# A change to a kernel

A Trainium2 kernel in raw Bass. Each change is traced through the code before it is run; then its result is given, and at the end why.

## The inputs

From the reference program:

~~~python
kernel_name = 'mk_seq_preln_d2_jaxref_r8_10c911'
~~~

The reference program's inputs, by name, type and shape:

~~~text
L0_attn_x: float32 [16, 512, 128]
L0_attn_Wq: float32 [128, 128]
L0_attn_Wk: float32 [128, 128]
L0_attn_Wv: float32 [128, 128]
L0_ffn_w_gate: int32 [384, 128]
L0_ffn_w_up: int32 [384, 128]
L0_ffn_w_down: int32 [128, 384]
L1_attn_mask: int32 [2, 256]
L1_attn_Wq: float32 [128, 128]
L1_attn_Wk: float32 [128, 128]
L1_attn_Wv: float32 [128, 128]
L1_attn_gq: float32 [8]
L1_attn_bq: float32 [8]
L1_attn_gk: float32 [8]
L1_attn_bk: float32 [8]
L1_attn_Wo: float32 [128, 128]
L1_attn_bo: float32 [128]
L1_ffn_norm_w: float32 [128]
L1_ffn_router_w: float32 [128, 8]
L1_ffn_w1: float32 [8, 128, 256]
L1_ffn_w3: float32 [8, 128, 256]
L1_ffn_w2: float32 [8, 256, 128]
~~~

## The kernel

This version passes the check below. Parts that the changes do not touch are left out, as marked.

~~~python
from contextlib import ExitStack
import concourse.bass as bass
from concourse import mybir
F32 = mybir.dt.float32
BF16 = mybir.dt.bfloat16
I32 = mybir.dt.int32
U32 = mybir.dt.uint32
ALU = mybir.AluOpType
ACT = mybir.ActivationFunctionType
X_AXIS = mybir.AxisListType.X
P = 128
BATCHES, SEQ, DIM = 16, 512, 128
# ... lines 13 to 19 left out
EXPERTS, FF, LOOPS = 8, 256, 2
NEG = -1e30
RSQRT_SEED = float(0x5F3759DF)
def at_least(eng, sem, count, most=None):
    if isinstance(count, int):
# ... lines 25 to 29 left out
def within(v, end):
    return not isinstance(v, int) or 0 <= v < end
# ... lines 32 to 53 left out
def tile_of(t, i):
    return t[:, bass.ds(i, 1), :].rearrange("p a d -> p (a d)")
# ... lines 56 to 89 left out
def setup(nc, sems, x_dram, x, w, mats, ints, tri):
    with ExitStack() as ctx:
# ... lines 92 to 97 left out
        x_in, w_in, small_in, const, scaled, turned, taken = (
            sem(s) for s in ("x_in", "w_in", "small_in", "const", "scaled", "turned", "taken"))
# ... lines 100 to 103 left out
        def _(sp):
            for k, (_, src) in enumerate(mats):
                sp.dma_start(raw[:, k, :], src).then_inc(w_in, 16)
            for k, (_, src) in enumerate(ints):
                sp.dma_start(rawi[:, k, :], src).then_inc(w_in, 16)
# ... lines 109 to 136 left out
        def _(pe):
            pe.wait_ge(const, 2)
            pe.wait_ge(w_in, 16 * n_mats)
# ... lines 140 to 147 left out
        def _(dve):
            dve.wait_ge(w_in, 16 * n_mats)
# ... lines 150 to 154 left out
def attention(nc, tag, x, w, causal):
    scale = 1.0 if causal else float(DIM) ** -0.5
    with ExitStack() as ctx:
# ... lines 158 to 216 left out
        def run(eng, step):
            for n in range(-6, 8):
                step(n // 8, n % 8)
            with eng.Fori(1, STEPS // 8 - 1) as g:
                for r in range(8):
                    step(g, r)
            for n in range(STEPS - 8, STEPS + 5):
                step(n // 8, n % 8)
# ... lines 225 to 230 left out
        def _(pe):
            pe.wait_ge(zeroed, 2)
            def step(g, r):
# ... lines 234 to 352 left out
            run(pe, step)
        @block.scalar
        def _(act):
            act.wait_ge(zeroed, 2)
            def step(g, r):
# ... lines 358 to 372 left out
                for u in range(16):
# ... lines 374 to 385 left out
                    if within(n - 1, STEPS) and 6 <= u < 10:
                        j = u - 6
                        half = slice(64 * (j % 2), 64 * (j % 2) + 64)
                        at_least(act, t2_made, n)
                        last = act.activation(Q2[half, (r - 1) % 2, j, :], psT[half, j // 2, :], ACT.Copy)
# ... lines 391 to 421 left out
            run(act, step)
        @block.vector
        def _(dve):
# ... lines 425 to 430 left out
            def step(g, r):
# ... lines 432 to 544 left out
            run(dve, step)
        @block.gpsimd
        def _(pool):
# ... lines 548 to 556 left out
            def step(g, r):
# ... lines 558 to 603 left out
                if not causal and within(n - 4, STEPS):
                    at_least(pool, fin_chain, 2 * (n - 3))
                    xs = x[:, bass.ds(4 * (b - 1), TILES), 32 * qd:32 * qd + 32]
                    pool.tensor_tensor(xs, xs, ao[:, 1 - par, :, 32 * qd:32 * qd + 32], ALU.add).then_inc(x_added, 1)
                if causal and qd == 0 and within(b - 2, BATCHES):
                    at_least(pool, g_used, 2 * (b - 2) + 2)
                    xs = x[:, bass.ds(4 * (b - 2), TILES), :]
                    pool.tensor_tensor(xs, xs, proj[:, :, :], ALU.add).then_inc(x_added, 1)
            run(pool, step)
def swiglu_int(nc, x, w):
    CH = HIDDEN // P
    with ExitStack() as ctx:
# ... lines 616 to 629 left out
        def run(eng, step):
            for b in range(-2, 2):
                step(b // 2, b % 2)
            with eng.Fori(1, BATCHES // 2 - 1) as g:
                for r in range(2):
                    step(g, r)
            for b in range(BATCHES - 2, BATCHES + 1):
                step(b // 2, b % 2)
        block = ctx.enter_context(nc.Block())
        @block.tensor
        def _(pe):
            def step(g, r):
# ... lines 642 to 665 left out
            run(pe, step)
        @block.scalar
        def _(act):
            def step(g, r):
# ... lines 670 to 680 left out
            run(act, step)
        @block.vector
        def _(dve):
            def step(g, r):
# ... lines 685 to 689 left out
                for c in range(CH):
# ... lines 691 to 696 left out
                    if c == 1 and within(b - 1, BATCHES):
                        at_least(dve, d_made, b)
                        xs = x[:, bass.ds(4 * (b - 1), TILES), :]
                        dve.tensor_tensor(xs, xs, ps[:, D[1 - r], :].rearrange("p (t d) -> p t d", d=DIM), ALU.add)\
                           .then_inc(x_added, 1)
            run(dve, step)
def experts(nc, x, z, w, tri, ins, out):
    HB = BATCHES // 2
    HT = HB * TILES
    CAP = (HT + 1) * P
    SLOT_TILES = 2 * HT + EXPERTS
    ITERS = HB // 2
    IT = HT // ITERS
    TPI = SLOT_TILES // ITERS
    UNITS = 2 * LOOPS
    RING = 6
    LAG = 4
    assert TPI % RING == 0 and TPI % 2 == 0
    with ExitStack() as ctx:
# ... lines 716 to 720 left out
        rows_out = [nc.dram_tensor(f"rows_out{a}", [SLOT_TILES * P, DIM], F32, kind="Internal").ap() for a in range(2)]
# ... lines 722 to 726 left out
        w13 = sb("w13", [P, EXPERTS, 2 * FF], F32)
        w2 = sb("w2", [P, EXPERTS, FF // P, DIM], F32)
        xin = sb("xin", [P, RING, DIM], F32)
        xinT = sb("xinT", [P, 2, P], F32)
        sg = sb("sg", [P, 2, FF], F32)
        h = sb("h", [P, 3, FF], F32)
        hT = sb("hT", [P, 2, FF], F32)
        y = sb("y", [P, RING, DIM], F32)
        expert_of = sb("expert_of", [1, 2, SLOT_TILES], I32)
        row_of = sb("row_of", [1, 2, SLOT_TILES], I32)
        end_of = sb("end_of", [1, 2, EXPERTS], I32)
        keep_sel = sb("keep_sel", [P, 2, 2, HT, EXPERTS], F32)
        keep_w = sb("keep_w", [P, 2, 2, HT], F32)
        keep_at = sb("keep_at", [P, 2, 2, HT], F32)
        stats = sb("stats", [P, IT, 6], F32)
        mean, diff, m2, var, rstd, tmp, ms = (
            sb(name, [P, IT], F32) for name in ("mean", "diff", "m2", "var", "rstd", "rtmp", "ms"))
        yg = sb("yg", [P, 2, IT, DIM], F32)
        zn = sb("zn", [P, IT, DIM], F32)
        xn = sb("xn", [P, IT, DIM], F32)
        rows = sb("rows", [P, IT, DIM], F32)
        xnT = sb("xnT", [P, IT * P], F32)
        lg, sh, sh2, pr, key, at = (
            sb(name, [P, IT, EXPERTS], F32) for name in ("lg", "sh", "sh2", "pr", "key", "at"))
        mx, tot, both, best = (sb(name, [P, IT], F32) for name in ("mx", "tot", "both", "best"))
        second = sb("second", [P, IT], F32)
        e2 = sb("e2", [P, IT], F32)
        sel = sb("sel", [P, 2, IT, EXPERTS], F32)
        selb = sb("selb", [P, IT + 1, EXPERTS], BF16)
        prod = sb("prod", [P, 2, IT, EXPERTS], F32)
        val = sb("val", [P, 2, IT], F32)
        gval = sb("gval", [P, 2, IT], F32)
        cum = sb("cum", [P, IT + 1, EXPERTS], F32)
        run_sum = sb("run_sum", [P, EXPERTS], F32)
        atw = sb("atw", [P, 2, IT], F32)
        scat_idx = sb("scat_idx", [P, 2, IT], I32)
        gat_idx = sb("gat_idx", [P, 2, IT], I32)
        region = sb("region", [P, EXPERTS], F32)
        iota_i = sb("iota_i", [P, SLOT_TILES], I32)
        iota_f = sb("iota_f", [P, SLOT_TILES], F32)
        reg_i = sb("reg_i", [P, EXPERTS], I32)
        fall_i = sb("fall_i", [P, EXPERTS], I32)
        full = sb("full", [P, EXPERTS, HT], F32)
        ntiles = sb("ntiles", [P, EXPERTS], F32)
        base = sb("base", [P, EXPERTS], F32)
        last_t = sb("last_t", [P, EXPERTS], F32)
        pair = sb("pair", [P, EXPERTS, EXPERTS], F32)
        passed = sb("passed", [1, SLOT_TILES, EXPERTS], F32)
        shares = sb("shares", [1, SLOT_TILES, EXPERTS], F32)
        tab = sb("tab", [1, 4, SLOT_TILES], F32)
        move = sb("move", [P, EXPERTS], F32)
        moved = sb("moved", [P, 2 * HT, EXPERTS], F32)
        moved_by = sb("moved_by", [P, 2 * HT], F32)
        falling = sb("falling", [P, EXPERTS], F32)
        nought = sb("nought", [P, DIM], F32)
        spare = sb("spare", [P, 2], F32)
        upper = sb("upper", [P, P], BF16)
        ones = sb("ones", [P, P], BF16)
        const, w_in = sem("const"), sem("w_in")
        x_loaded = [sem(f"x_loaded{s}") for s in range(RING)]
        y_stored = [sem(f"y_stored{s}") for s in range(RING)]
        x_turned, x_copied = sem("x_turned"), sem("x_copied")
        gu_made, sg_ready, h_ready = sem("gu_made"), sem("sg_ready"), sem("h_ready")
        h_turned, h_copied = sem("h_turned"), sem("h_copied")
        y_made, y_ready = sem("y_made"), sem("y_ready")
        gather_go, scatter_go = sem("gather_go"), sem("scatter_go")
        gathered, scattered = sem("gathered"), sem("scattered")
        gat_ready, xn_ready, t_made, t_used = sem("gat_ready"), sem("xn_ready"), sem("t_made"), sem("t_used")
        r_made, shifted, exp_ready = sem("r_made"), sem("shifted"), sem("exp_ready")
        rows_ready = sem("rows_ready")
        second_ready, e2_ready = sem("second_ready"), sem("e2_ready")
        sel_ready, k_made, scat_ready = sem("sel_ready"), sem("k_made"), sem("scat_ready")
        tables, padded, x_done, out_done = sem("tables"), sem("padded"), sem("x_done"), sem("out_done")
        side_chain, table_chain = sem("side_chain"), sem("table_chain")
        def run(ph, eng, step):
            step(0)
            with eng.Fori(1, ITERS - 1) as j:
                step(j)
            step(ITERS - 1)
# ... lines 806 to 812 stand in the diff
        @block.sync
        def _(sp):
            sp.dma_start(w13[:, :, 0:FF], ins["L1_ffn_w1"].rearrange("e d f -> d e f")).then_inc(w_in, 16)
            sp.dma_start(w13[:, :, FF:2 * FF], ins["L1_ffn_w3"].rearrange("e d f -> d e f")).then_inc(w_in, 16)
            for e in range(EXPERTS):
                sp.dma_start(w2[:, e, :, :], ins["L1_ffn_w2"][e].rearrange("(c f) d -> f c d", f=P)).then_inc(w_in, 16)
            for u in range(UNITS):
                sp.wait_ge(tables, u + 1)
                for e in range(EXPERTS):
                    end = sp.value_load(end_of[0:1, u % 2, e:e + 1], min_val=CAP * e, max_val=CAP * e + HT * P)
                    sp.dma_start(rows_in[u % 2][bass.ds(end, P), :], nought[:, :]).then_inc(padded, 16)
                sp.wait_ge(padded, 16 * EXPERTS * (u + 1))
                sp.wait_ge(scattered, 16 * 2 * HT * (u + 1))
                def step(j):
                    for i in range(TPI):
                        n = SLOT_TILES * u + TPI * j + i
                        row = sp.value_load(row_of[0:1, u % 2, bass.ds(TPI * j + i, 1)],
                                            min_val=0, max_val=EXPERTS * CAP - P)
                        at_least(sp, x_turned, n - RING + 1)
                        sp.dma_start(xin[:, i % RING, :], rows_in[u % 2][bass.ds(row, P), :])\
                          .then_inc(x_loaded[i % RING], 16)
                run(u, sp, step)
# ... lines 835 to 866 stand in the diff
                        for c in range(FF // P):
                            mm = pe.matmul(ps[:, Y, 0:DIM], hT[:, i % 2, c * P:(c + 1) * P],
                                           w2[:, bass.ds(e, 1), c, :].rearrange("p a d -> p (a d)"),
                                           start=(c == 0), stop=(c == FF // P - 1))
                        mm.then_inc(y_made, 1)
                def step(j):
                    for i in range(TPI):
                        if 0 <= ph < UNITS:
                            tile(j, i)
                        for stage in stages(ph, j, i) if ph + 1 < UNITS else []:
                            q = ITERS * (ph + 1) + j
                            if stage == 11:
                                at_least(pe, xn_ready, q + 1)
                                at_least(pe, t_used, 2 * q)
                                for t in range(IT):
                                    mm = pe.transpose(psT[:, t * P:(t + 1) * P], xn[:, t, :], w["ident"][:, :])
                                    if t % 4 == 3:
                                        mm.then_inc(t_made, 1)
                            if stage == 12:
                                at_least(pe, t_used, 2 * q + 2)
                                at_least(pe, scat_ready, q)
                                for t in range(IT):
                                    mm = pe.matmul(psR[:, t, :], xnT[:, t * P:(t + 1) * P], w["router"][:, :],
                                                   start=True, stop=True)
                                mm.then_inc(r_made, 1)
                            if stage == 15:
                                at_least(pe, sel_ready, q + 1)
                                pe.matmul(psK, upper[:, :], selb[:, :, :], start=True, stop=False)
                                for t in range(IT):
                                    mm = pe.matmul(psK[:, t + 1:, :], ones[:, :],
# ... lines 897 to 933 stand in the diff
                            tile(j, i)
                        for stage in stages(ph, j, i) if ph + 1 < UNITS else []:
                            q = ITERS * (ph + 1) + j
                            if stage == 11:
                                at_least(act, r_made, q)
                                for a in range(2):
                                    at_least(act, t_made, 2 * q + a + 1)
                                    act.activation(xnT[:, 4 * P * a:4 * P * (a + 1)], ps[:, T + a, :], ACT.Copy,
                                                   scale=w["norm_w"][:, 0:1]).then_inc(t_used, 1)
                            if stage == 17:
                                at_least(act, scattered, 16 * 2 * IT * q)
                                act.activation(rows[:, :, :], xn[:, :, :], ACT.Copy).then_inc(rows_ready, 1)
                            if stage == 14:
                                at_least(act, shifted, q + 1)
                                act.activation(pr[:, :, :], sh[:, :, :], ACT.Exp).then_inc(exp_ready, 1)
                                at_least(act, second_ready, q + 1)
                                act.activation(e2[:, :], second[:, :], ACT.Exp).then_inc(e2_ready, 1)
                    if ph - 1 >= UNITS - 2:
                        store_out(ph - 1, j)
                def store_out(u, j):
                    n = HT * (u % 2) + IT * j
                    if not isinstance(n, int):
                        n = act.snap(n)
# ... lines 957 to 968 stand in the diff
            pool.iota(iota_i[:, :], [[1, SLOT_TILES]], base=0, channel_multiplier=0)
            pool.iota(reg_i[:, :], [[CAP, EXPERTS]], base=0, channel_multiplier=0)
            pool.iota(fall_i[:, :], [[-1, EXPERTS]], base=EXPERTS, channel_multiplier=0)
            pool.memset(nought[:, :], 0.0)
            pool.memset(upper[:, :], 1.0)
            pool.memset(ones[:, :], 1.0).then_inc(const, 1)
            pool.wait_ge(const, 1)
            pool.affine_select(out=upper[:, :], in_=upper[:, :], compare_op=ALU.is_gt, fill=0.0, base=0,
                               pattern=[[1, P]], channel_multiplier=-1).then_inc(const, 1)
            for ph in range(-1, UNITS + 1):
                if ph + 1 < UNITS and ph >= 1:
                    for s in range(RING):
                        pool.wait_ge(x_loaded[s], 16 * (SLOT_TILES // RING) * ph)
                if ph >= 1:
                    for s in range(RING):
                        pool.wait_ge(y_stored[s], 16 * (SLOT_TILES // RING) * ph)
                def gather(j):
                    m = ITERS * (ph - 1) + j
                    at_least(pool, gat_ready, m + 1)
                    at_least(pool, gather_go, m)
                    pool.tensor_tensor(spare[:, 0:1], nought[:, 0:1], nought[:, 0:1], ALU.add).then_inc(gather_go, 1)
                    for k in range(2):
                        for t in range(IT):
                            pool.indirect_dma_start(yg[:, k, t, :], None, rows_out[(ph - 1) % 2],
                                                    bass.IndirectOffsetOnAxis(ap=gat_idx[:, k, t:t + 1], axis=0))\
                                .then_inc(gathered, 16)
                def scatter(j):
                    q = ITERS * (ph + 1) + j
                    at_least(pool, rows_ready, q + 1)
                    at_least(pool, scat_ready, q + 1)
                    at_least(pool, scatter_go, q)
                    pool.tensor_tensor(spare[:, 1:2], nought[:, 0:1], nought[:, 0:1], ALU.add).then_inc(scatter_go, 1)
                    for k in range(2):
                        for t in range(IT):
                            pool.indirect_dma_start(rows_in[(ph + 1) % 2],
                                                    bass.IndirectOffsetOnAxis(ap=scat_idx[:, k, t:t + 1], axis=0),
                                                    rows[:, t, :], None).then_inc(scattered, 16)
                def step(j):
                    if ph >= 1 and not (isinstance(j, int) and j == ITERS - 1):
                        gather(j + 1)
                    if ph + 1 < UNITS:
                        scatter(j)
                if ph >= 1:
                    gather(0)
                run(ph, pool, step)
        @block.vector
        def _(dve):
            dve.wait_ge(const, 2)
            dve.tensor_copy(iota_f[:, :], iota_i[:, :])
            dve.tensor_copy(region[:, :], reg_i[:, :])
            dve.tensor_copy(falling[:, :], fall_i[:, :])
            dve.memset(selb[:, IT, :], 0.0)
            dve.memset(run_sum[:, :], 0.0).then_inc(const, 1)
            dve.wait_ge(const, 3)
            def side_links(ph):
                if ph + 1 >= UNITS:
                    return 2
                return (2 if ph >= 1 else LN_LINKS + 1) + MOMENT_LINKS + 2 + RSQRT_LINKS + 1 + 20
            for ph in range(-1, UNITS + 1):
# ... lines 1028 to 1049 stand in the diff
                def add_rows(c, j, k, t0):
                    for t in range(t0, t0 + IT // 2):
                        old = tile_of(z, HT * half + IT * j + t) if k == 0 else zn[:, t, :]
                        last = dve.scalar_tensor_tensor(zn[:, t, :], yg[:, k, t, :], gval[:, k, t:t + 1], old,
                                                        ALU.mult, ALU.add)
                    return last
                def bn(src):
                    for t in range(IT):
                        last = dve.bn_stats(stats[:, t, :], src(t))
                    return last
                def moments(c):
                    even, odd = stats[:, :, 1], stats[:, :, 4]
                    dve.tensor_tensor(mean[:, :], even, odd, ALU.add)
                    dve.tensor_tensor(m2[:, :], stats[:, :, 2], stats[:, :, 5], ALU.add)
                    c.link(dve.tensor_tensor(diff[:, :], even, odd, ALU.subtract))
                    dve.tensor_scalar(mean[:, :], mean[:, :], 0.5, None, ALU.mult)
                    dve.tensor_scalar(m2[:, :], m2[:, :], 1.0 / DIM, None, ALU.mult)
                    c.link(dve.scalar_tensor_tensor(diff[:, :], diff[:, :], 0.25, diff[:, :], ALU.mult, ALU.mult))
                    c.link(dve.tensor_tensor(var[:, :], m2[:, :], diff[:, :], ALU.add))
                def over(t):
                    return t[:, :].unsqueeze(2).to_broadcast([P, IT, EXPERTS])
                def each_tile(t, n=IT):
                    return t.unsqueeze(1).to_broadcast([P, n, EXPERTS])
                def choose(c, k, scores, top):
                    c.link(dve.tensor_tensor(key[:, :, :], scores, over(top), ALU.is_equal))
                    c.link(dve.tensor_tensor(key[:, :, :], key[:, :, :], each_tile(falling[:, :]), ALU.mult))
                    c.link(dve.tensor_reduce(best[:, :], key[:, :, :], X_AXIS, ALU.max))
                    c.link(dve.tensor_tensor(sel[:, k, :, :], key[:, :, :], over(best), ALU.is_equal))
                def side(c, j, stage):
                    q = ITERS * (ph + 1) + j
                    gathers, routes = ph >= 1, ph + 1 < UNITS
                    if gathers:
                        if stage == 0:
                            at_least(dve, gathered, 16 * 2 * IT * (ITERS * (ph - 1) + j + 1))
                            add_rows(c, j, 0, 0)
                        if stage == 1:
                            c.link(add_rows(c, j, 0, IT // 2))
                        if stage == 2:
                            add_rows(c, j, 1, 0)
# ... lines 1089 to 1095 stand in the diff
                            at_least(dve, x_done, ITERS * (ph - UNITS + 1) + j + 1)
                    else:
                        if stage == 0:
                            c.link(bn(lambda t: tile_of(x, HT * half + IT * j + t)))
                        if stage == 1:
                            moments(c)
                            c.link(dve.tensor_scalar(var[:, :], var[:, :], 1e-5, None, ALU.add))
                        if stage == 2:
                            rsqrt_seed(c, rstd[:, :], var[:, :])
                            c.link(newton(c, rstd[:, :], var[:, :], tmp[:, :]))
                        if stage == 3:
                            c.link(newton(c, rstd[:, :], var[:, :], tmp[:, :]))
                            c.link(newton(c, rstd[:, :], var[:, :], tmp[:, :]))
                        if stage == 4:
                            for t in range(IT):
                                last = dve.tensor_scalar(zn[:, t, :], tile_of(x, HT * half + IT * j + t),
                                                         mean[:, t:t + 1], rstd[:, t:t + 1], ALU.subtract, ALU.mult)
                            c.link(last)
                    if not routes:
                        return
                    if stage == 5:
                        c.link(bn(lambda t: zn[:, t, :]))
                    if stage == 6:
                        moments(c)
                        dve.tensor_tensor(ms[:, :], mean[:, :], mean[:, :], ALU.mult)
                        c.link(dve.tensor_copy(z[:, bass.ds(HT * half + IT * j, IT), :], zn[:, :, :]))
                    if stage == 7:
                        c.link(dve.scalar_tensor_tensor(var[:, :], var[:, :], 1e-6, ms[:, :], ALU.add, ALU.add))
                        rsqrt_seed(c, rstd[:, :], var[:, :])
                    if stage in (7, 8, 9):
                        c.link(newton(c, rstd[:, :], var[:, :], tmp[:, :]))
                    if stage in (9, 10):
                        if stage == 9:
                            at_least(dve, rows_ready, q)
                        for t in range(IT // 2 * (stage - 9), IT // 2 * (stage - 8)):
                            last = dve.tensor_scalar(xn[:, t, :], zn[:, t, :], rstd[:, t:t + 1], None, ALU.mult)
                        if stage == 10:
                            last.then_inc(xn_ready, 1)
                    if stage == 12:
                        at_least(dve, r_made, q + 1)
                        c.link(dve.tensor_copy(lg[:, :, :], psR))
                        c.link(dve.tensor_reduce(mx[:, :], lg[:, :, :], X_AXIS, ALU.max))
                        dve.tensor_tensor(sh[:, :, :], lg[:, :, :], over(mx), ALU.subtract).then_inc(shifted, 1)
                    if stage == 13:
                        choose(c, 0, lg[:, :, :], mx)
                        at_least(dve, shifted, q + 1)
                        c.link(dve.scalar_tensor_tensor(sh2[:, :, :], sel[:, 0, :, :], -3.4e38, sh[:, :, :],
                                                        ALU.mult, ALU.add))
                        dve.tensor_reduce(second[:, :], sh2[:, :, :], X_AXIS, ALU.max).then_inc(second_ready, 1)
                    if stage == 14:
                        at_least(dve, second_ready, q + 1)
                        choose(c, 1, sh2[:, :, :], second)
                        dve.tensor_tensor(selb[:, 0:IT, :], sel[:, 0, :, :], sel[:, 1, :, :], ALU.add)\
                            .then_inc(sel_ready, 1)
                    if stage == 15:
                        at_least(dve, exp_ready, q + 1)
                        c.link(dve.tensor_reduce(tot[:, :], pr[:, :, :], X_AXIS, ALU.add))
                        dve.tensor_copy(keep_sel[:, half, :, tiles_at(j), :].rearrange("p k t e -> p k (t e)"),
                                        sel[:, :, :, :].rearrange("p k t e -> p k (t e)"))
                        c.link(dve.reciprocal(val[:, 0, :], tot[:, :]))
                        at_least(dve, e2_ready, q + 1)
                        c.link(dve.tensor_tensor(val[:, 1, :], e2[:, :], val[:, 0, :], ALU.mult))
                        c.link(dve.scalar_tensor_tensor(both[:, :], val[:, 0, :], 1e-9, val[:, 1, :], ALU.add, ALU.add))
                    if stage == 16:
                        c.link(dve.reciprocal(both[:, :], both[:, :]))
                        dve.tensor_tensor(keep_w[:, half, :, tiles_at(j)], val[:, :, :],
                                          both[:, :].unsqueeze(1).to_broadcast([P, 2, IT]), ALU.mult)
                        at_least(dve, k_made, q + 1)
                        c.link(dve.tensor_tensor(cum[:, :, :], psK, each_tile(run_sum[:, :], IT + 1), ALU.add))
                        dve.tensor_copy(run_sum[:, :], cum[:, IT, :])
                        c.link(dve.tensor_tensor(at[:, :, :], cum[:, 0:IT, :], each_tile(region[:, :]), ALU.add))
                    if stage == 17:
                        c.link(dve.tensor_tensor(prod[:, :, :, :], sel[:, :, :, :],
                                                 at[:, :, :].unsqueeze(1).to_broadcast([P, 2, IT, EXPERTS]), ALU.mult))
                        c.link(dve.tensor_reduce(atw[:, :, :], prod[:, :, :, :], X_AXIS, ALU.add))
                        at_least(dve, scattered, 16 * 2 * IT * q)
                        dve.tensor_copy(scat_idx[:, :, :], atw[:, :, :])
                        dve.tensor_copy(keep_at[:, half, :, tiles_at(j)], atw[:, :, :]).then_inc(scat_ready, 1)
                        at_least(dve, scat_ready, q + 1)
                def make_tables(u):
                    par = u % 2
                    c = Chain(dve, table_chain, TABLE_LINKS * u)
                    count = run_sum[:, :]
                    def per(t, n, k=P):
                        return t.unsqueeze(1).to_broadcast([k, n, EXPERTS])
                    c.link(dve.tensor_scalar(full[:, :, :], iota_f[:, 0:HT].unsqueeze(1).to_broadcast([P, EXPERTS, HT]),
                                             float(P), None, ALU.mult))
                    c.link(dve.tensor_tensor(full[:, :, :], count.unsqueeze(2).to_broadcast([P, EXPERTS, HT]),
                                             full[:, :, :], ALU.is_gt))
                    c.link(dve.tensor_reduce(ntiles[:, :], full[:, :, :], X_AXIS, ALU.add))
                    c.link(dve.tensor_tensor(pair[:, :, :], tri[:, :, :], per(ntiles[:, :], EXPERTS), ALU.mult))
                    c.link(dve.tensor_reduce(base[:, :], pair[:, :, :], X_AXIS, ALU.add))
                    dve.scalar_tensor_tensor(move[:, :], base[:, :], float(P), region[:, :], ALU.mult, ALU.subtract)
                    c.link(dve.tensor_tensor(last_t[:, :], base[:, :], ntiles[:, :], ALU.add))
                    c.link(dve.tensor_tensor(passed[:, :, :], iota_f[0:1, :].unsqueeze(2).to_broadcast([1, SLOT_TILES, EXPERTS]),
                                             per(last_t[0:1, :], SLOT_TILES, 1), ALU.is_ge))
                    c.link(dve.tensor_tensor(shares[:, :, :], passed[:, :, :], per(ntiles[0:1, :], SLOT_TILES, 1), ALU.mult))
                    expert, before, live, row = (tab[:, k, :] for k in range(4))
                    dve.tensor_reduce(before, shares[:, :, :], X_AXIS, ALU.add)
                    c.link(dve.tensor_reduce(expert, passed[:, :, :], X_AXIS, ALU.add))
                    c.link(dve.tensor_tensor(before, iota_f[0:1, :], before, ALU.subtract))
                    dve.tensor_scalar(before, before, float(P), None, ALU.mult)
                    dve.tensor_scalar(live, expert, EXPERTS - 0.5, None, ALU.is_lt)
                    c.link(dve.tensor_scalar(row, expert, float(CAP), None, ALU.mult))
                    c.link(dve.tensor_tensor(row, row, before, ALU.add))
                    if u >= 2:
                        dve.wait_ge(y_made, SLOT_TILES * (u - 1))
                    dve.tensor_tensor(row_of[0:1, par, :], row, live, ALU.mult)
                    dve.tensor_tensor(end_of[0:1, par, :], count[0:1, :], region[0:1, :], ALU.add)
                    c.link(dve.tensor_tensor(expert_of[0:1, par, :], expert, live, ALU.mult))
                    keep = keep_sel[:, u % 2, :, :, :].rearrange("p k t e -> p (k t) e")
                    where = keep_at[:, u % 2, :, :].rearrange("p k t -> p (k t)")
                    c.link(dve.tensor_tensor(moved[:, :, :], keep, per(move[:, :], 2 * HT), ALU.mult))
                    c.link(dve.tensor_reduce(moved_by[:, :], moved[:, :, :], X_AXIS, ALU.add))
                    dve.memset(run_sum[:, :], 0.0)
                    dve.tensor_tensor(where, where, moved_by[:, :], ALU.add).then_inc(tables, 1)
                    dve.wait_ge(tables, u + 1)
                    assert c.n == TABLE_LINKS
                def step(j):
                    c = Chain(dve, side_chain, links_before + side_links(ph) * j)
                    for i in range(TPI):
                        if 0 <= ph < UNITS:
                            tile(j, i)
# ... lines 1219 to 1230 stand in the diff
    with ExitStack() as ctx:
        def sb(name, shape, dt):
            return ctx.enter_context(nc.sbuf_tensor(name, shape, dt))
        x = sb("x", [P, BATCHES * TILES, DIM], F32)
        w = {
            "ident": sb("ident", [P, P], F32), "identb": sb("identb", [P, P], BF16),
            "mask_qk": sb("mask_qk", [P, P], BF16), "mask_kq": sb("mask_kq", [P, P], BF16),
            "ffn_gate": sb("ffn_gate", [P, HIDDEN // P, P], F32), "ffn_up": sb("ffn_up", [P, HIDDEN // P, P], F32),
            "ffn_down": sb("ffn_down", [P, HIDDEN // P, P], F32),
            "gain": sb("gain", [P, 2, HD], F32), "offset": sb("offset", [P, 2, HD], F32),
            "bo": sb("bo", [P, DIM], F32), "norm_w": sb("norm_w", [P, 1], F32),
            "router": sb("router", [P, EXPERTS], F32),
        }
        tri = sb("tri", [P, EXPERTS, EXPERTS], F32)
        names = ("L0_attn_Wq", "L0_attn_Wk", "L0_attn_Wv", "L1_attn_Wq", "L1_attn_Wk", "L1_attn_Wv", "L1_attn_Wo")
        square = {s: sb(s + "T", [P, P], F32) for s in names}
        w["small"] = [
            (w["gain"][:, 0, :], ins["L1_attn_gq"].partition_broadcast(P)),
            (w["gain"][:, 1, :], ins["L1_attn_gk"].partition_broadcast(P)),
            (w["offset"][:, 0, :], ins["L1_attn_bq"].partition_broadcast(P)),
            (w["offset"][:, 1, :], ins["L1_attn_bk"].partition_broadcast(P)),
            (w["bo"][:, :], ins["L1_attn_bo"].partition_broadcast(P)),
            (w["norm_w"][:, :], ins["L1_ffn_norm_w"].rearrange("(d a) -> d a", a=1)),
            (w["router"][:, :], ins["L1_ffn_router_w"]),
        ]
        mats = [(square[s][:, :], ins[s]) for s in names]
        ints = []
        for c in range(HIDDEN // P):
            ints.append((w["ffn_gate"][:, c, :], ins["L0_ffn_w_gate"][c * P:(c + 1) * P, :]))
            ints.append((w["ffn_up"][:, c, :], ins["L0_ffn_w_up"][c * P:(c + 1) * P, :]))
            ints.append((w["ffn_down"][:, c, :], ins["L0_ffn_w_down"][:, c * P:(c + 1) * P]))
        rows = "b (t p) d -> p (b t) d"
        setup(nc, None, ins["L0_attn_x"].rearrange(rows, p=P), x, w, mats, ints, tri)
        layer0 = dict(w, wq=square["L0_attn_Wq"], wk=square["L0_attn_Wk"], wv=square["L0_attn_Wv"])
        attention(nc, "l0_", x, layer0, causal=False)
        swiglu_int(nc, x, w)
        layer1 = dict(w, wq=square["L1_attn_Wq"], wk=square["L1_attn_Wk"], wv=square["L1_attn_Wv"],
                      wo=square["L1_attn_Wo"])
        attention(nc, "l1_", x, layer1, causal=True)
        z = sb("z", [P, BATCHES * TILES, DIM], F32)
        experts(nc, x, z, w, tri, ins, out.rearrange(rows, p=P))
_INS = ['L0_attn_x', 'L0_attn_Wq', 'L0_attn_Wk', 'L0_attn_Wv', 'L0_ffn_w_gate', 'L0_ffn_w_up', 'L0_ffn_w_down',
        'L1_attn_Wq', 'L1_attn_Wk', 'L1_attn_Wv', 'L1_attn_gq', 'L1_attn_bq', 'L1_attn_gk', 'L1_attn_bk',
        'L1_attn_Wo', 'L1_attn_bo', 'L1_ffn_norm_w', 'L1_ffn_router_w', 'L1_ffn_w1', 'L1_ffn_w3', 'L1_ffn_w2']
def kernel(**inputs):
    import numpy as _np
    import concourse.bacc as _bacc
    from concourse import mybir as _mybir
    from concourse.bass_utils import run_bass_kernel_spmd as _run
    nc = _bacc.Bacc("TRN2", target_bir_lowering=False, num_devices=1)
    arrays, args = {}, {}
    for name in _INS:
        a = _np.ascontiguousarray(inputs[name])
        arrays[f"in_{name}_dram"] = a
        args[name] = nc.dram_tensor(f"in_{name}_dram", a.shape, _mybir.dt.from_np(a.dtype), kind="ExternalInput").ap()
    out = nc.dram_tensor("out_0_dram", (BATCHES, SEQ, DIM), F32, kind="ExternalOutput").ap()
    two_layers(nc, args, out)
    r = _run(nc, [arrays], core_ids=[0])
    return r.results[0]["out_0_dram"]
~~~

## The check

Each version is built for the chip and then run in the instruction-level simulator with its race detector on. The run must end, and the outputs must be finite and agree with the reference within bounds. A version can fail by a data race, a semaphore race, a deadlock, NaN or inf, wrong values, a read of memory that it has not written, or a refusal by the build. The simulator fills memory that was never written with NaN and refuses most reads of bytes that still belong to an earlier tile. The race detector takes semaphore waits and drains, with what follows from them, as order. Queue order serves between TensorE's matmuls and transposes, except in the row-tile case below; on another engine it does not order a compute instruction's write after an earlier compute instruction's read, whatever the distance. It also counts as data races, when nothing orders them, two engines on one PSUM bank and 32-partition quadrant, reads included; two matmuls from different row tiles of one tiling mode into one bank and quadrant; and two Pool instructions in which different Q7 cores both read or both write the same 16 partitions, the cores being counted from each operand's start partition. A wait on an engine's compute instruction covers its earlier compute instructions. Most reads of SBUF or PSUM bytes last written under another tensor's name are refused, padding included.

## Change 1, to the kernel above

~~~diff
--- before.py
+++ after.py
@@ -806,7 +806,7 @@
         STAGES = 18
         def stages(ph, j, i):
             if ph >= 1 and isinstance(j, int) and j == 0:
-                return [s for s in (2 * (i - 9), 2 * (i - 9) + 1) if 0 <= s < STAGES]
+                return [s for s in (2 * (i - 8), 2 * (i - 8) + 1) if 0 <= s < STAGES]
             return [i] if i < STAGES else []
         TABLE_LINKS = 15
         block = ctx.enter_context(nc.Block())
@@ -835,32 +835,31 @@
         @block.tensor
         def _(pe):
             pe.wait_ge(const, 3)
-            pe.wait_ge(w_in, 16 * (2 + EXPERTS))
             held = [pe.alloc_register(f"expert{k}") for k in range(RING)]
-            for ph in range(-1, UNITS + 1):
+            for ph in range(-1, UNITS):
                 def expert(i):
                     return pe.snap(held[i % RING], min_val=0, max_val=EXPERTS - 1)
                 def tile(j, i):
-                    n, end = SLOT_TILES * ph + TPI * j + i, SLOT_TILES * UNITS
-                    if within(n, end):
+                    n, v = SLOT_TILES * ph + TPI * j + i, TPI * j + i
+                    if within(v, SLOT_TILES):
                         at_least(pe, x_loaded[i % RING], 16 * (SLOT_TILES // RING * ph + TPI // RING * j + i // RING + 1))
                         at_least(pe, x_copied, n)
                         pe.transpose(ps[:, X, 0:P], xin[:, i % RING, :], w["ident"][:, :]).then_inc(x_turned, 1)
-                    if within(n - 1, end):
+                    if within(v - 1, SLOT_TILES):
                         at_least(pe, x_copied, n)
                         at_least(pe, h_ready, n - 2)
                         pe.matmul(ps[:, GU[(i - 1) % 2], :], xinT[:, (i - 1) % 2, :],
                                   w13[:, bass.ds(expert(i), 1), :].rearrange("p a f -> p (a f)"),
                                   start=True, stop=True).then_inc(gu_made, 1)
-                    if within(n, end):
+                    if within(v, SLOT_TILES):
                         pe.reg_load(held[(i + 1) % RING], expert_of[0:1, ph % 2, bass.ds(TPI * j + i, 1)])
-                    if within(n - 3, end):
+                    if within(v - 3, SLOT_TILES):
                         at_least(pe, h_ready, n - 2)
                         at_least(pe, h_copied, n - 3)
                         for c in range(FF // P):
                             mm = pe.transpose(ps[:, H, c * P:(c + 1) * P], h[:, i % 3, c * P:(c + 1) * P], w["ident"][:, :])
                         mm.then_inc(h_turned, 1)
-                    if within(n - LAG, end):
+                    if within(v - LAG, SLOT_TILES):
                         e = expert(i - LAG + 1)
                         at_least(pe, h_copied, n - 3)
                         at_least(pe, y_ready, n - 4)
@@ -897,37 +896,36 @@
                                                    selb[:, t, :].unsqueeze(1).to_broadcast([P, IT - t, EXPERTS]),
                                                    start=False, stop=(t == IT - 1))
                                 mm.then_inc(k_made, 1)
-                if ph == UNITS:
+                if ph == 0:
+                    pe.wait_ge(w_in, 16 * (2 + EXPERTS))
+                run(ph, pe, step)
+                if ph >= 0:
                     for i in range(LAG):
-                        tile(0, i)
-                else:
-                    run(ph, pe, step)
+                        tile(ITERS, i)
         @block.scalar
         def _(act):
             for ph in range(-1, UNITS + 1):
                 def tile(j, i):
-                    n, end = SLOT_TILES * ph + TPI * j + i, SLOT_TILES * UNITS
-                    if within(n, end):
+                    n, v = SLOT_TILES * ph + TPI * j + i, TPI * j + i
+                    if within(v, SLOT_TILES):
                         at_least(act, x_turned, n + 1)
                         at_least(act, gu_made, n - 1)
                         act.activation(xinT[:, i % 2, :], ps[:, X, 0:P], ACT.Copy, scale=w["norm_w"][:, 0:1])\
                            .then_inc(x_copied, 1)
-                    if within(n - 1, end):
+                    if within(v - 1, SLOT_TILES):
                         at_least(act, gu_made, n)
                         at_least(act, h_ready, n - 2)
                         act.activation(sg[:, (i - 1) % 2, :], ps[:, GU[(i - 1) % 2], 0:FF], ACT.Silu).then_inc(sg_ready, 1)
-                    if within(n - 3, end):
+                    if within(v - 3, SLOT_TILES):
                         at_least(act, h_turned, n - 2)
                         at_least(act, y_made, n - 4)
                         act.activation(hT[:, (i - 3) % 2, :], ps[:, H, 0:FF], ACT.Copy).then_inc(h_copied, 1)
-                    if within(n - LAG - 1, end):
-                        s, back = (i - LAG - 1) % RING, TPI * j + i - LAG - 1
-                        if isinstance(back, int) and back < 0:
-                            unit, to = ph - 1, P * (SLOT_TILES + back)
-                        else:
-                            unit, to = ph, act.snap(P * back)
+                    if within(v - LAG - 1, SLOT_TILES):
+                        s, to = (i - LAG - 1) % RING, P * (v - LAG - 1)
+                        if not isinstance(to, int):
+                            to = act.snap(to)
                         at_least(act, y_ready, n - LAG)
-                        act.dma_start(rows_out[unit % 2][bass.ds(to, P), :], y[:, s, :]).then_inc(y_stored[s], 16)
+                        act.dma_start(rows_out[ph % 2][bass.ds(to, P), :], y[:, s, :]).then_inc(y_stored[s], 16)
                 def step(j):
                     for i in range(TPI):
                         if 0 <= ph < UNITS:
@@ -957,12 +955,13 @@
                     at_least(act, x_done, ITERS * (u - UNITS + 2) + j + 1)
                     act.dma_start(out[:, bass.ds(n, IT), :], x[:, bass.ds(n, IT), :]).then_inc(out_done, 16)
                 if ph == UNITS:
-                    for i in range(LAG + 1):
-                        tile(0, i)
                     with act.Fori(0, ITERS) as j:
                         store_out(ph - 1, j)
                 else:
                     run(ph, act, step)
+                if 0 <= ph < UNITS:
+                    for i in range(LAG + 1):
+                        tile(ITERS, i)
             act.wait_ge(out_done, 16 * 2 * ITERS)
         @block.gpsimd
         def _(pool):
@@ -1028,22 +1027,23 @@
                 half = (ph + 1) % 2
                 links_before = ITERS * sum(side_links(k) for k in range(-1, ph))
                 def tile(j, i):
-                    n, end = SLOT_TILES * ph + TPI * j + i, SLOT_TILES * UNITS
-                    if within(n - 1, end):
+                    n, v = SLOT_TILES * ph + TPI * j + i, TPI * j + i
+                    if within(v - 1, SLOT_TILES):
                         k = (i - 1) % 2
                         at_least(dve, sg_ready, n)
                         at_least(dve, h_turned, n - 3)
                         dve.tensor_tensor(h[:, (i - 1) % 3, :], ps[:, GU[k], FF:2 * FF], sg[:, k, :], ALU.mult).then_inc(h_ready, 1)
-                    if within(n - LAG, end):
+                    if within(v - LAG, SLOT_TILES):
                         s = (i - LAG) % RING
                         at_least(dve, y_made, n - LAG + 1)
-                        if within(n - LAG - RING, end):
+                        if within(n - LAG - RING, SLOT_TILES * UNITS):
                             done = SLOT_TILES // RING * ph + TPI // RING * j + (i - LAG - RING) // RING + 1
                             at_least(dve, y_stored[s], 16 * done)
                         dve.tensor_copy(y[:, s, :], ps[:, Y, 0:DIM]).then_inc(y_ready, 1)
                 def tiles_at(j):
                     return bass.ds(IT * j, IT)
-                def gather_index(j):
+                def gather_index(ph, j):
+                    half = (ph + 1) % 2
                     dve.tensor_scalar(gval[:, :, :], keep_w[:, half, :, tiles_at(j)], 1.0, None, ALU.mult)
                     dve.tensor_copy(gat_idx[:, :, :], keep_at[:, half, :, tiles_at(j)]).then_inc(gat_ready, 1)
                     at_least(dve, gat_ready, ITERS * (ph - 1) + j + 1)
@@ -1089,7 +1089,7 @@
                         if stage == 3:
                             c.link(add_rows(c, j, 1, IT // 2))
                             if not (isinstance(j, int) and j == ITERS - 1):
-                                gather_index(j + 1)
+                                gather_index(ph, j + 1)
                         if stage == 4 and not routes:
                             xs = x[:, bass.ds(HT * half + IT * j, IT), :]
                             dve.tensor_tensor(xs, xs, zn[:, :, :], ALU.add).then_inc(x_done, 1)
@@ -1219,12 +1219,11 @@
                         for stage in stages(ph, j, i):
                             side(c, j, stage)
                     assert c.n == side_links(ph), (ph, c.n, side_links(ph))
-                if ph == UNITS:
+                run(ph, dve, step)
+                if 0 <= ph < UNITS:
                     for i in range(LAG):
-                        tile(0, i)
-                if ph >= 1:
-                    gather_index(0)
-                run(ph, dve, step)
+                        tile(ITERS, i)
+                    gather_index(ph + 1, 0)
                 if ph + 1 < UNITS:
                     make_tables(ph + 1)
 def two_layers(nc, ins, out):
~~~

### Trace

1. The hunks.
- H1, `stages`: for `ph >= 1`, `j == 0`, stages start at i = 8 instead of 9.
- H2, TensorE: `w_in` wait moved; loop ends at `UNITS - 1`; guards use the per-phase index `v` against `SLOT_TILES`.
- H3, TensorE: `w_in` wait at `ph == 0`; tail `tile(ITERS, 0..3)` after every phase. ScalarE: guards on `v`; store to `rows_out[ph % 2]` at `P * (v - 5)`.
- H4, ScalarE: tail `tile(ITERS, 0..4)` after every phase.
- H5, VectorE: guards on `v`; `gather_index(ph, j)` forms its own `half`.
- H6: call adapted.
- H7, VectorE: tail per phase, then `gather_index(ph + 1, 0)` before `make_tables(ph + 1)`.

2. Constants. HB = 8, TILES = 4 (512/128), HT = 32, SLOT_TILES = 72, ITERS = 4, IT = 8, TPI = 18, UNITS = 4. The tail has v = 72 + i and n = 72(ph + 1) + i, the same n and i as `tile(0, i)` of the next phase, so ring slots and wait counts are unchanged.

3. Is each piece of tile work done once? For phase ph, TensorE does transposes for v = 0..71, `gu` for v = 1..72, `h` for v = 3..74, `y` for v = 4..75; the tail reaches 75. ScalarE stores for v = 5..76; its tail reaches 76. VectorE does `h` for v = 1..72 and `y` for v = 4..75. Inside `Fori(1, 3)` v runs 18..53, all live. Each count is 72 per phase, as before.

4. Can the tails block? TensorE tail, ph = 0, n = 72: `x_copied >= 72` (ScalarE, main loop), `h_ready >= 70`, then `gu_made` = 72; the `h` part waits `h_ready >= 70`, `h_copied >= 69`; the `y` part waits `y_ready >= 68`. All come from earlier n of the same phase. VectorE at n = 72 waits `sg_ready >= 72`, which ScalarE gives at its n = 72 after `gu_made >= 72`. VectorE at n = 75, i = 3: `done` = 0 + 3·4 + (−7 // 6) + 1 = 11, slot s = 5, tile 71, previous store tile 65, the eleventh on slot 5. At ph = 1, j = 0, i = 4: `done` = 12 + (−1) + 1 = 12, slot 0, tile 66, stored in the tail of phase 0. At ph = 0 the guard `n - 10` still skips the first ring. Nothing in a tail needs the next phase's `tables`, so no cycle forms.

5. Registers. Tile v loads `held[(i + 1) % 6]`. In the tail `expert(0)` reads `held[0]`, loaded at i = 17 for tile 71; `expert(i - 3)` at i = 3 is `held[0]` too, and no load runs in the tail. At the next phase `held[1]` is loaded at i = 0 and used at i = 1. These match.

6. ScalarE store. Tail: `to` = 128·(67..71), unit `ph`, equal to the old `SLOT_TILES + back` case. The largest row end is 72·128, the size of `rows_out`.

7. Moved `w_in` wait. `w13` and `w2` are read only in `tile`, which first runs at ph = 0, after the wait for 160. Phase −1 reads `ident`, `router`, `upper`, `ones`, none loaded on this `w_in`. The dropped ph = UNITS trip held only the tail.

8. `gather_index(ph + 1, 0)`: which `keep_at` half? Inner `half` = (ph + 2) % 2 = ph % 2, unit ph. Its last update is `where += moved_by` in `make_tables(ph)`, followed by `dve.wait_ge(tables, u + 1)`. `make_tables(ph + 1)` touches the other half. `keep_w` of that half was written in phase ph − 1 with many linked waits since. The wait `gat_ready >= 4·ph + 1` matches: four increments per gathering phase, the first from this call.

9. Write of `gat_idx` after Pool's earlier gathers read it. For ph >= 1 the last gather of the phase, j = 3, was met at stage 0 by `gathered >= 16·16·(4(ph − 1) + 4)`, the full count. That orders the write. For ph = 0 it is the first write.

10. Write of `gval` after VectorE's own reads in `add_rows`. Stage 3 ends with `c.link(add_rows(...))`; the inner call at stage 3 relies on the same link one line later, and a wait on that instruction covers earlier ones. `Chain` is left out; stage 12's read after `c.link` depends on it waiting. Closed by that link.

11. Pool's gather writes `yg` after `gat_ready >= m + 1`; that increment follows the stage 3 link, so the reads of `yg` are over. `rows_out` is read after `y_stored[s] >= 16·12·ph`, met by the tail stores. Is `gathered` met by mixed increments? `gather(1)` is issued after `gat_ready`, which VectorE raises at stage 3, after its stage 0 wait. For `gather(0)` of the next phase, the increment comes after the j = 3 wait. The gating is kept.

12. `make_tables(u)` overwriting `expert_of`, `row_of`, `end_of` of parity u % 2, read in phase u − 2: the wait `y_made >= 72(u − 1)` stands, and phase u − 1 has by then run whole. TensorE reads `expert_of` for phase ph at i = 0 after `x_loaded`, which follows SP's `tables` wait.

13. H1: pairs (0,1) at i = 8 up to (16,17) at i = 16; i = 17 gives 18, 19, dropped. All 18 stages appear, so `c.n` holds. Does the earlier start deadlock? Stage 0 at i = 8 needs `gathered`, which needs Pool past `x_loaded`, `y_stored` of phase ph − 1 and `gat_ready`, all from before the phase. TensorE, ScalarE and VectorE share `stages`, so the tile-to-stage order is common. At i = 13 VectorE does tile, 10; TensorE tile, 11; ScalarE tile, 11. At i = 14 TensorE does 12 after `t_used`. At i = 15 VectorE does 14, 15 with ScalarE's 14 and TensorE's 15. The pattern is the old one shifted by one. Tiles 0..7 need SP loads, gated by `tables >= ph + 1` and `scattered >= 16·64·(ph + 1)`; the last scatter needs `rows_ready` and `scat_ready` from stage 17 of j = 3, issued before the tails.

14. PSUM. Banks X, GU, H, Y keep their waits by n. New neighbours: bank X at the next phase's v = 0 waits `x_copied >= n`; `gu` at v = 1 waits `h_ready >= n - 2`, `sg` likewise; `h` at v = 3 waits `h_copied >= n - 3`; `hT` waits `y_made >= n - 4`; `y` waits `y_ready >= n - 4`. Reordering only makes them met earlier. The bank assignment (lines 806 to 812 region and 716 to 726) is left out, so sharing with `psK`, `psR` cannot be traced; VectorE's tail reads of GU and Y follow its `psK` read, and TensorE's tail follows its stage 15 as tiles did before.

15. Weighing. Counts, slots and registers are preserved, and no cycle or unordered access was found. The riskiest new access is the early write of `gat_idx` and `gval` in `gather_index(ph + 1, 0)`, closed by the stage 0 `at_least(dve, gathered, ...)` and the stage 3 `c.link`. The version is expected to pass.

Verdict before the run: it passes the check (chance of passing: 85 in 100).

### Result

The version passed the check.

## Why change 1 passed

A near version deadlocked:

~~~text
DeadlockException: Deadlock detected!
simulate(): machine quiescent with 5 timeline(s) still parked — deadlock:
  The program has branches, so an instruction said to be still to come may never run.
  Core 0: ACT is stuck at I-40237 (UnconditionalBranch, just after kernel.py:928): moe_out_done (Sem224) is 64 and must be >= 128. Everything found on this core that adds to it has run; ACT I-34313 (DMACopy, kernel.py:956) is the last in program order.
[cut]
~~~

From that version to this one:

~~~diff
--- before.py
+++ after.py
@@ -837,5 +837,5 @@
             pe.wait_ge(const, 3)
             held = [pe.alloc_register(f"expert{k}") for k in range(RING)]
-            for ph in range(-1, UNITS + 1):
+            for ph in range(-1, UNITS):
                 def expert(i):
                     return pe.snap(held[i % RING], min_val=0, max_val=EXPERTS - 1)
@@ -905,5 +905,5 @@
         @block.scalar
         def _(act):
-            for ph in range(-1, UNITS):
+            for ph in range(-1, UNITS + 1):
                 def tile(j, i):
                     n, v = SLOT_TILES * ph + TPI * j + i, TPI * j + i
~~~

The weak place is the end of the phase loops. The rule comes from the code: every final wait needs all its increments issued. ScalarE ends on `act.wait_ge(out_done, 16 * 2 * ITERS)`, which is 128, or eight stores. Four come from `step` at ph = 3, under `ph - 1 >= UNITS - 2`. The other four come only from the `if ph == UNITS:` branch with `store_out(ph - 1, j)`. ScalarE's `range(-1, UNITS + 1)` keeps that trip, and `if 0 <= ph < UNITS` keeps the new tail out of it.

The near version cut ScalarE's loop to `range(-1, UNITS)`. Only four stores ran, and the message shows it: `moe_out_done` is 64, must reach 128, and everything that adds to it has run.

TensorE needs the opposite bound, because its tail is guarded only by `if ph >= 0`. With `UNITS + 1`, `tile(ITERS, 0)` at ph = 4 has n = 360 and waits for `x_copied` to reach 360, while ScalarE gives 288. TensorE was likely stuck there too; the message is cut before naming it. `range(-1, UNITS)` removes that trip in the passing version. The pass is the simulator's; the chip is not run.

The trace in hindsight. Steps 3 and 4 carried the forecast: 72 increments per phase and no cycle in the tails. Step 7 noted the dropped TensorE trip but never tested the unbounded `if ph >= 0` tail. No step counted `out_done` to 128, the risk the near version shows.

Step 4 is false at "tile 66, stored in the tail of phase 0": ScalarE stores tile v − 5, so tile 66 goes out at v = 71, in the main loop; the tail stores 67 to 71. The count 12 stands.

Steps 2 (`TILES`), 10 (`Chain`) and 14 (bank assignment) rested on left-out lines; the pass settles them for the simulator. Step 14 is wrong to name lines 806 to 812 as left out: they stand in the diff and hold no bank assignment.

To carry over. When a pipeline tail moves from an extra last trip into every phase, check each engine's loop bound on its own: what else the last trip issues, and whether the tail's guard excludes it. Then count the increments against each final wait.
